# A change to a kernel

A Trainium2 kernel in raw Bass. Each change is traced through the code before it is run; then its result is given, and at the end why.

## The inputs

The reference program's inputs, by name, type and shape:

~~~text
x: float32 [128, 64, 128]
ctx_1024: float32 [128, 64, 128]
_lenS2: int32 [128]
mask_BxS_bf1: bool [128, 64]
L0_attn_WQ: float32 [128, 128]
L0_attn_bQ: float32 [128]
L0_attn_WK: float32 [128, 128]
L0_attn_bK: float32 [128]
L0_attn_WV: float32 [128, 128]
L0_attn_bV: float32 [128]
L0_attn_WO: float32 [8, 128]
L0_attn_bO: float32 [128]
L0_xattn_Wq: float32 [128, 128]
L0_xattn_bq: float32 [128]
L0_xattn_Wk: float32 [128, 128]
L0_xattn_bk: float32 [128]
L0_xattn_Wv: float32 [128, 128]
L0_xattn_bv: float32 [128]
L0_xattn_Wo: float32 [128, 128]
L0_xattn_bo: float32 [128]
L0_ffn_w1: float32 [512, 128]
L0_ffn_conv_w: float32 [512, 1, 3]
L0_ffn_conv_b: float32 [512]
L0_ffn_w2: float32 [128, 512]
L1_attn_Wq: float32 [128, 128]
L1_attn_bq: float32 [128]
L1_attn_Wk: float32 [128, 128]
L1_attn_bk: float32 [128]
L1_attn_Wv: float32 [128, 128]
L1_attn_bv: float32 [128]
L1_attn_Wo: float32 [128, 128]
L1_attn_bo: float32 [128]
L1_attn_gamma: float32 [128]
L1_attn_beta: float32 [128]
L1_xattn_Wq: float32 [128, 128]
L1_xattn_bq: float32 [128]
L1_xattn_Wk: float32 [128, 128]
L1_xattn_bk: float32 [128]
L1_xattn_Wv: float32 [128, 128]
L1_xattn_bv: float32 [128]
L1_xattn_Wf: float32 [128, 128]
L1_xattn_bf: float32 [128]
L1_ffn_router_w: float32 [8, 128]
L1_ffn_gate_proj: float32 [8, 128, 352]
L1_ffn_up_proj: float32 [8, 128, 352]
L1_ffn_down_proj: float32 [8, 352, 128]
L2_attn_ln1_w: float32 [4, 128]
L2_attn_tm_mix_k: float32 [4, 1, 1, 128]
L2_attn_tm_mix_v: float32 [4, 1, 1, 128]
L2_attn_tm_mix_r: float32 [4, 1, 1, 128]
L2_attn_tm_k_w: float32 [4, 128, 128]
L2_attn_tm_v_w: float32 [4, 128, 128]
L2_attn_tm_r_w: float32 [4, 128, 128]
L2_attn_tm_o_w: float32 [4, 128, 128]
L2_attn_time_decay: float32 [4, 128]
L2_attn_time_first: float32 [4, 128]
L2_attn_ln2_w: float32 [4, 128]
L2_attn_cm_mix_k: float32 [4, 1, 1, 128]
L2_attn_cm_mix_r: float32 [4, 1, 1, 128]
L2_attn_cm_k_w: float32 [4, 512, 128]
L2_attn_cm_v_w: float32 [4, 128, 512]
L2_attn_cm_r_w: float32 [4, 128, 128]
L2_attn_lnf_w: float32 [128]
L2_xattn_W: float32 [128, 128]
L2_xattn_b: float32 [128]
L2_ffn_Wg: float32 [128, 8]
L2_ffn_bg: float32 [8]
L2_ffn_W1: float32 [8, 128, 512]
L2_ffn_b1: float32 [8, 512]
L2_ffn_W2: float32 [8, 512, 128]
L2_ffn_b2: float32 [8, 128]
L3_attn_Wq: float32 [128, 128]
L3_attn_bq: float32 [128]
L3_attn_Wk: float32 [128, 128]
L3_attn_bk: float32 [128]
L3_attn_Wv: float32 [128, 128]
L3_attn_bv: float32 [128]
L3_attn_rel_emb: float32 [16, 511]
L3_xattn_Wq1: float32 [128, 512]
L3_xattn_Wk1: float32 [128, 512]
L3_xattn_Wv1: float32 [128, 512]
L3_xattn_Wk2: float32 [128, 512]
L3_xattn_Wv2: float32 [128, 512]
L3_xattn_Wo: float32 [512, 128]
L3_xattn_bo: float32 [128]
L3_ffn_slot_query: float32 [1, 16, 128]
L3_ffn_d_Wq: float32 [128, 128]
L3_ffn_d_Wk: float32 [128, 128]
L3_ffn_d_Wv: float32 [128, 128]
L3_ffn_d_Wo: float32 [128, 128]
L3_ffn_d_bq: float32 [128]
L3_ffn_d_bk: float32 [128]
L3_ffn_d_bv: float32 [128]
L3_ffn_d_bo: float32 [128]
L3_ffn_c_Wq: float32 [128, 128]
L3_ffn_c_Wk: float32 [128, 128]
L3_ffn_c_Wv: float32 [128, 128]
L3_ffn_c_Wo: float32 [128, 128]
L3_ffn_c_bq: float32 [128]
L3_ffn_c_bk: float32 [128]
L3_ffn_c_bv: float32 [128]
L3_ffn_c_bo: float32 [128]
L3_ffn_e_ln_g: float32 [16, 128]
L3_ffn_e_ln_b: float32 [16, 128]
L3_ffn_e_W1: float32 [16, 128, 512]
L3_ffn_e_b1: float32 [16, 512]
L3_ffn_e_Wg: float32 [16, 128, 512]
L3_ffn_e_bg: float32 [16, 512]
L3_ffn_e_W2: float32 [16, 512, 128]
L3_ffn_e_b2: float32 [16, 128]
~~~

## The kernel

This version passes the check below. Parts that the changes do not touch are left out, as marked.

~~~python
from contextlib import ExitStack
import numpy as np
import concourse.bass as bass
from concourse import mybir
F32 = mybir.dt.float32
BF16 = mybir.dt.bfloat16
U8 = mybir.dt.uint8
I32 = mybir.dt.int32
ALU = mybir.AluOpType
ACT = mybir.ActivationFunctionType
AX = mybir.AxisListType.X
P = 128
B, S = 128, 64
T = B * S
H, DH = 16, 8
G = 4
BANK = 512
ROUND = 1.5 * 2.0 ** 23
class Scope:
# ... lines 20 to 27 left out
    def sbs(self, name, shape, dt=F32):
        return [self.sb(f"{name}{u}", shape, dt) for u in range(self.flights)]
# ... lines 30 to 32 left out
    def sem(self, name):
        self.semaphores.append(self.nc.alloc_semaphore(f"{self.name}_{name}"))
        return self.semaphores[-1]
    def sems(self, name):
        return [self.sem(f"{name}{u}") for u in range(self.flights)]
class Early:
# ... lines 39 to 43 left out
    def load(self, sp):
        for n, source in self.source.items():
            sp.dma_start(self.tile[n][:], source).then_inc(self.loaded, 16)
    def wait(self, eng):
        eng.wait_ge(self.loaded, 16 * len(self.tile))
class Norm:
    def __init__(self, s, name, width, k, mean, var, eps, after=None):
        self.width, self.k, self.mean, self.var = width, k, mean, var
        self.eps = k["eps5"] if eps == 1e-5 else k["eps6"]
        self.r = s.sbs(name + "_r", [P, width])
        if after:
            self.xc, self.sq, self.rs = after.xc, after.sq, after.rs
            self.r_ready, self.mean_ready, self.xc_ready = after.r_ready, after.mean_ready, after.xc_ready
            self.sq_ready, self.var_ready, self.ln_ready = after.sq_ready, after.var_ready, after.ln_ready
            self.rs_ready = after.rs_ready
            return
        self.xc = s.sbs(name + "_xc", [P, width])
        self.sq = s.sbs(name + "_sq", [P, width])
        self.rs = s.sbs(name + "_rs", [P, width])
        self.r_ready = s.sems(name + "_r_ready")
        self.mean_ready = s.sems(name + "_mean_ready")
        self.xc_ready = s.sems(name + "_xc_ready")
        self.sq_ready = s.sems(name + "_sq_ready")
        self.var_ready = s.sems(name + "_var_ready")
        self.ln_ready = s.sems(name + "_ln_ready")
        self.rs_ready = s.sems(name + "_rs_ready")
    def pe_mean(self, pe, u, n):
        pe.wait_ge(self.r_ready[u], n)
        pe.matmul(self.mean[u], self.k["avg"][:], self.r[u][:], start=True, stop=True) \
# ... lines 73 to 77 left out
    def act_square(self, act, u, n):
        act.wait_ge(self.xc_ready[u], n)
        act.activation(self.sq[u][:], self.xc[u][:], ACT.Square).then_inc(self.sq_ready[u], 1)
    def pe_var(self, pe, u, n):
        pe.wait_ge(self.sq_ready[u], n)
        pe.matmul(self.var[u], self.k["avg"][:], self.sq[u][:], start=True, stop=True) \
            .then_inc(self.var_ready[u], 1)
    def act_rstd(self, act, u, n):
        act.wait_ge(self.var_ready[u], n)
        act.activation(self.sq[u][:], self.var[u], ACT.Ln, bias=self.eps) \
            .then_inc(self.ln_ready[u], 1)
        act.wait_ge(self.ln_ready[u], n)
        act.activation(self.rs[u][:], self.sq[u][:], ACT.Exp, scale=-0.5).then_inc(self.rs_ready[u], 1)
    def dve_close(self, dve, u, n, dst, closed):
        dve.wait_ge(self.xc_ready[u], n)
        dve.wait_ge(self.rs_ready[u], n)
        dve.tensor_tensor(dst, self.xc[u][:], self.rs[u][:], ALU.mult).then_inc(closed[u], 1)
def beside(*parts):
    steps = [(place, n, step, at) for n, (part, at) in enumerate(parts) for place, step in part]
# ... lines 97 to 107 left out
def staggered(turns, period, *steps):
    for _, j, m in sorted((m * period + place, j, m) for j, (place, _) in enumerate(steps) for m in range(turns)):
        steps[j][1](m)
def interleaved(*groups):
    order = sorted((start + (m - first) * period + place, g, j, m) for g, (first, turns, start, period, steps) in enumerate(groups)
                   for j, (place, _) in enumerate(steps) for m in range(first, first + turns))
    for _, g, j, m in order:
        groups[g][4][j][1](m)
PLACES = {
    "causal": (7.6, {
            "KV": -10.58, "Q": -10.31, "S": -7.29, "B0": -8.46, "B1": -8.20, "T0": -1.85, "T1": -0.97,
# ... lines 119 to 142 stand in the diff
LATER = ("iota", "ticket", "before", "ones", "resets", "dump", "rank")
X_PIECES = 8
OUT_PIECES = 16
def wide_mha(nc, k, name, cross, w, col, scale, at, out_mult=1.0, has_wo=True, add_q=False, bias=None,
# ... lines 147 to 152 stand in the diff
        w_mean, bk, bo, b_in = s.sb("w_mean", [P, 1]), s.sb("bk", [P, 1]), s.sb("bo", [P, 1]), s.sb("b_in", [P, 1])
        wx = s.sb("wx", [P, P]) if add_q else k["center"]
        bias_sb = s.sb("bias", [P, S if causal else 16 * S]) if bias is not None else None
        added = (s.sb("added", [P, S], BF16) if causal else bias_sb) if on_pe else None
        both_rows = s.sb("both_rows", [P, P], BF16 if causal else F32) if on_pe else None
        mask_sb = early.tile["mask"] if rowmask else None
        Qt, Kt = s.sbs("Qt", [P, CT]), s.sbs("Kt", [P, CT])
        Kbd = s.sbs("Kbd", [P, NB, 4, S])
        Vt = s.sbs("Vt", [P, NB // 2, P])
        Vz = s.sbs("Vz", [P, 2, NB, G, 32])
        E = s.sbs("E", [P, 32, S])
        PT = s.sbs("PT", [P, 4, BANK])
# ... lines 165 to 176 stand in the diff
        lz_ready, rz_ready, on_ready, r_ready, sq_ready, ln_ready, rs_ready, closed = (s.sem(x) for x in (
            "lz_ready", "rz_ready", "on_ready", "r_ready", "sq_ready", "ln_ready", "rs_ready", "closed"))
        block = ctx.enter_context(nc.Block())
        xres, cols = k["x"], k["cols"]
        by_bias = [half for half in range(2) if bias is not None and half not in on_pe]
        src = k["ctx"] if cross else xres
        PERIOD, place = at
        def wait_weights(eng):
            if early is None:
# ... lines 186 to 193 left out
        emptied = {"KV": [k_ready, vt_ready], "Q": [q_ready], **{f"T{g}": [pt_ready[g]] for g in range(G)}}
        uses = [(use, t) for _, use, t in sorted((t * PERIOD + place[use], use, t) for use in emptied for t in range(NT))]
        turn_of = {use: n for n, use in enumerate(uses)}
        def bank(use, t):
            return ps[:, 4 + turn_of[use, t] % 2, :]
        def wait_emptied(pe, use, t):
            if turn_of[use, t] >= 2:
# ... lines 201 to 206 stand in the diff
            else:
                act.activation(dst, from_psum, ACT.Ln, bias=eps).then_inc(first, 1)
            act.wait_ge(first, t + 1)
            act.activation(dst, dst, ACT.Exp, scale=power).then_inc(second, 1)
        @block.sync
        def _(sp):
            if early is None:
                for tile, part in zip(W, w):
                    sp.dma_start(tile[:], part).then_inc(loaded, 16)
            if bias is not None and arriving is None:
                sp.dma_start(bias_sb[:], bias).then_inc(bias_loaded, 16)
            if arriving is not None:
                x_loaded, rest_loaded, d = arriving
                for q, piece_loaded in enumerate(x_loaded):
                    c = slice(q * T // X_PIECES, (q + 1) * T // X_PIECES)
# ... lines 222 to 238 stand in the diff
            pool.memset(Vz[1][:], 0.0).then_inc(zeroed, 1)
            pool.wait_ge(zeroed, 1)
            issued = {"kbd": 0, "v": 0}
            def spread_k(t):
                u = t % 2
                if issued["v"]:
                    pool.wait_ge(v_ready, issued["v"])
# ... lines 246 to 253 left out
                issued["kbd"] = t + 1
            def spread_v(t):
# ... lines 256 to 259 left out
                pool.wait_ge(kbd_ready, issued["kbd"])
# ... lines 261 to 268 left out
            staggered(NT, PERIOD, (place["kbd"], spread_k), (place["vz"], spread_v))
        @block.tensor
        def _(pe):
# ... lines 272 to 280 left out
            def keys_values(t):
                wait_emptied(pe, "KV", t)
                if arriving is not None and t * CT % (T // X_PIECES) == 0:
                    pe.wait_ge(arriving[0][t * CT // (T // X_PIECES)], 16)
# ... lines 285 to 293 left out
            def add_bias(half):
                def step(t):
# ... lines 296 to 299 left out
                    for b2 in range(2):
                        g, rows = 2 * half + b2, slice(64 * b2, 64 * b2 + 64)
# ... lines 302 to 353 left out
                m.then_inc(zo_mm, 1)
            def project_out(t):
                pe.wait_ge(on_ready, t + 1)
                if t >= 1:
                    pe.wait_ge(ln_ready if centred else closed, t)
                y = pe.matmul(ps[:, 7, 0:CT], W[3][:] if has_wo else k["center"][:], On[t % 2][:], start=True, stop=centred)
                if not centred:
                    y = pe.matmul(ps[:, 7, 0:CT], wx[:], x_of(t), start=False, stop=True)
# ... lines 362 to 368 stand in the diff
                      (place["ZO"], outputs), (place["y"], project_out), (place["var"], variance))
        def copy_queries(eng):
            def step(t):
                eng.wait_ge(q_mm, t + 1)
                if t >= 2:
                    eng.wait_ge(s_mm, t - 1)
                made = bank("Q", t)[:, 0:CT]
                if rowmask is None:
# ... lines 377 to 393 left out
        def _(act):
# ... lines 395 to 414 left out
            def reciprocal_sums(t):
# ... lines 416 to 418 left out
                log_then_exp(act, rz[t % 2][:], ps[:, 6, 0:CT], lz_ready, rz_ready, t, -1.0)
            def square(t):
                act.wait_ge(y_mm if not centred else r_ready, t + 1)
                if t == 0 and not centred:
                    act.wait_ge(bo_ready, 1)
                if t >= 2:
                    act.wait_ge(var_mm, t - 1)
                if centred:
                    act.activation(sq[t % 2][:], r[t % 2][:], ACT.Square).then_inc(sq_ready, 1)
                else:
# ... lines 429 to 437 stand in the diff
                      (place["z"], reciprocal_sums), (place["sq"], square), (place["ln"], rstd),
                      *([(place["qc"], copy_queries(act))] if rowmask is None else []))
        @block.vector
        def _(dve):
            dve.tensor_scalar(bk[:], column("bk"), scale, None, ALU.mult).then_inc(bk_ready, 1)
            if on_pe:
                dve.wait_ge(bias_loaded, 16)
                if causal:
                    dve.tensor_copy(added[:], bias_sb[:])
                for b2 in range(2):
                    rows = slice(64 * b2, 64 * b2 + 64)
# ... lines 449 to 488 left out
            def subtract(half):
                def step(t):
                    u, rows = t % 2, slice(16 * half, 16 * half + 16)
# ... lines 492 to 504 left out
                dve.wait_ge(rz_ready, t + 1)
                if t >= 2:
                    dve.wait_ge(y_mm, t - 1)
                dve.tensor_tensor(On[t % 2][:], ps[:, 6, CT:2 * CT], rz[t % 2][:], ALU.mult).then_inc(on_ready, 1)
            def residual(t):
                dve.wait_ge(y_mm, t + 1)
                if t >= 2:
                    dve.wait_ge(closed, t - 1)
# ... lines 513 to 519 stand in the diff
                    dve.scalar_tensor_tensor(x_of(t), ps[:, 7, 0:CT], bo[:, 0:1], rs[t % 2][:], ALU.add, ALU.mult) \
                        .then_inc(closed, 1)
            staggered(NT, PERIOD, (place["max0"], row_max(0)), (place["sub0"], subtract(0)), (place["max1"], row_max(1)),
                      (place["sub1"], subtract(1)), (place["norm"], normalise), (place["close"], close),
                      *[(place[f"bias{half}"], add_bias(half)) for half in by_bias],
                      *[(place[f"T{g}c"], copy_turned(dve, g)) for g in by_dve],
                      *([(place["qc"], copy_queries(dve))] if rowmask is not None else []),
                      *([(place["res"], residual)] if centred else []))
def quantised_ffn(nc, k, early):
    CT, NS, HT = 512, 4, 4
    NT, CLOSE_AFTER = T // CT, 5
    with ExitStack() as ctx:
# ... lines 532 to 540 left out
        sq = s.sbs("sq", [P, CT])
        var, rs = s.sb("var", [P, T // P]), s.sb("rs", [P, T // P])
        ps = ctx.enter_context(nc.psum_tensor("L0_ffn_ps", [P, 8, BANK], F32))
# ... lines 544 to 547 left out
        h_mm, c_mid, c_left, c_ready, silu_ready, t3_mm, scale2, aq_half, aq_ready, t4_mm, aT_ready = (s.sems(x) for x in (
            "h_mm", "c_mid", "c_left", "c_ready", "silu_ready", "t3_mm", "scale2", "aq_half", "aq_ready", "t4_mm", "aT_ready"))
        y_mm, r_ready, sq_ready, var_mm, var_ready, ln_ready, rs_ready, wide_mm, closed = (s.sem(x) for x in (
            "y_mm", "r_ready", "sq_ready", "var_mm", "var_ready", "ln_ready", "rs_ready", "wide_mm", "closed"))
# ... lines 552 to 583 left out
        def _(pe):
            def turn_tokens(t):
# ... lines 586 to 590 left out
                if t == 0:
                    pe.wait_ge(w_abs, 2)
                    pe.matmul(ps[:, 0, 0:2], k["avg"][:], wsum[:], start=True, stop=True).then_inc(w_total, 1)
# ... lines 594 to 646 left out
            def variance(t):
                pe.wait_ge(sq_ready, t + 1)
                for j in range(NS):
                    m = pe.matmul(ps[:, 7, j:j + 1], sq[t % 2][:, j * P:(j + 1) * P], k["avg"][:, 0:1], start=True, stop=True)
                m.then_inc(var_mm, 1)
            def widen(t):
                pe.wait_ge(rs_ready, t // 4 + 1)
# ... lines 654 to 656 left out
                for j in range(NS):
                    c0 = NS * t + j
                    m = pe.matmul(ps[:, 7, j * P:(j + 1) * P], rs[:, c0:c0 + 1].to_broadcast([P, P]), ident[:],
# ... lines 660 to 666 left out
        def _(act):
# ... lines 668 to 722 left out
            def square(t):
                act.wait_ge(r_ready, t + 1)
                if t >= 2:
                    act.wait_ge(var_mm, t - 1)
                act.activation(sq[t % 2][:], x_of(t), ACT.Square).then_inc(sq_ready, 1)
            def rstd(t):
                if t % 4 < 3:
                    return
                part = slice(NS * (t - 3), NS * (t + 1))
                act.wait_ge(var_ready, t + 1)
                act.preload_act_table_set("natural_log_exp_and_others")
                act.activation(rs[:, part], var[:, part], ACT.Ln, bias=k["eps5"]).then_inc(ln_ready, 1)
                act.wait_ge(ln_ready, t // 4 + 1)
                act.activation(rs[:, part], rs[:, part], ACT.Exp, scale=-0.5).then_inc(rs_ready, 1)
# ... lines 737 to 742 left out
        def _(dve):
# ... lines 744 to 751 left out
            def token_range(t):
# ... lines 753 to 755 left out
                token_scales(t % 2, 0, slice(0, NS), ps[:, 6, :].rearrange("p (t c) -> p t c", t=NS), scale1, t)
# ... lines 757 to 806 left out
            def hidden_range(half):
                def step(t):
# ... lines 809 to 811 left out
                    token_scales(t % 2, 1, slice(2 * half, 2 * half + 2), pair("t3a" if half == 0 else "t3b", t),
# ... lines 813 to 818 left out
            def keep_variance(t):
                dve.wait_ge(var_mm, t + 1)
                dve.tensor_copy(var[:, NS * t:NS * (t + 1)], ps[:, 7, 0:NS]).then_inc(var_ready, 1)
            def close(t):
                dve.wait_ge(wide_mm, t + 1)
                dve.tensor_tensor(x_of(t), x_of(t), ps[:, 7, :], ALU.mult).then_inc(closed, 1)
            staggered(NT, 14.4, (0.0, lambda t: t and token_range(t)), (6.7, tokens_back), (8.7, copy_tokens),
# ... lines 826 to 828 left out
                      (27.2, hidden_range(1)), (46.6, residual), (51.4, keep_variance), (129.4, close))
def linear_attention(nc, k, early, col):
    CT, NS = 512, 4
    NB, NT = CT // S, T // CT
    with ExitStack() as ctx:
# ... lines 834 to 841 left out
        ps = ctx.enter_context(nc.psum_tensor("L1_attn_ps", [P, 8, BANK], F32))
# ... lines 843 to 864 left out
        def _(pe):
# ... lines 866 to 921 left out
            def variance_a(t):
# ... lines 923 to 925 left out
                pe.matmul(ps[:, 7, :], k["avg"][:], sa[t % 2][:], start=True, stop=True).then_inc(va_mm, 1)
# ... lines 927 to 930 left out
            def variance_b(t):
                pe.wait_ge(sqb_ready, t + 1)
                pe.wait_ge(lna_ready, t + 1)
                pe.matmul(ps[:, 7, :], k["avg"][:], sb[t % 2][:], start=True, stop=True).then_inc(vb_mm, 1)
# ... lines 935 to 938 left out
        def _(act):
# ... lines 940 to 983 left out
            def rstd_b(t):
                act.wait_ge(vb_mm, t + 1)
                act.activation(sb[t % 2][:], ps[:, 7, :], ACT.Ln, bias=k["eps5"]).then_inc(lnb_ready, 1)
# ... lines 987 to 992 left out
        def _(dve):
# ... lines 994 to 1054 left out
            def close(t):
                dve.wait_ge(rsb_ready, t + 1)
                dve.tensor_tensor(x_of(t), rb[t % 2][:], sb[t % 2][:], ALU.mult).then_inc(closed, 1)
            staggered(NT, 10.5, (13.8, low_keys), (12.7, low_queries), (17.5, feature_keys),
                      (19.4, feature_queries), (19.8, add_values), (30.4, mask_pairs),
                      (35.7, residual_a), (42.3, normal), (44.7, residual_b), (62.3, close))
def routed_experts(nc, k, d, name, early, ahead=()):
    gated = name == "L1_ffn"
    NE, NT, RING = 8, T // P, 8
    SLOTS = 2 * NT + NE
    TURNS = SLOTS // RING
# ... lines 1066 to 1069 left out
    CT, NQ, QT = 4 * P, T // (4 * P), 4
    xrows = nc.dram_tensor(name + "_xrows", (T, P), F32, kind="Internal").ap()
    yrows = nc.dram_tensor(name + "_yrows", ((2 * NT + SLOTS) * P, P), F32, kind="Internal").ap()
    with ExitStack() as ctx:
        s = Scope(nc, ctx, name)
        wide = s.sb("wide", [P, P + NE])
# ... lines 1076 to 1080 left out
        iota, ticket, before, total_of, resets, dump, rank = (
            k[x] for x in ("iota", "ticket", "before", "ones", "resets", "dump", "rank"))
# ... lines 1083 to 1087 left out
        place, hi, lo = (s.sb(x, [P, 2 * NT]) for x in ("place", "hi", "lo"))
# ... lines 1089 to 1104 left out
        sq, rs = ([t[:].rearrange("p e j -> p (e j)") for t in free] for free in ((lg, pr, eq), (hot1, hot2, both)))
        ps = s.psum("ps")
        wide_ready, loaded, route, shifted, exp_ready, hot_ready, second_ready, count_mm, hi_ready, row_ready, apart_ready, col_ready = (
            s.sem(x) for x in ("wide_ready", "loaded", "route", "shifted", "exp_ready", "hot_ready", "second_ready",
# ... lines 1109 to 1114 left out
        gu_mm, sg_ready, m_ready, mT_mm, mT_ready = (s.sems(x) for x in (
# ... lines 1116 to 1118 left out
        half_sum, weighed, mixed, xc_mm, sq_ready, var_mm, ln_ready, rs_ready, closed = (s.sem(x) for x in (
            "half_sum", "weighed", "mixed", "xc_mm", "sq_ready", "var_mm", "ln_ready", "rs_ready", "closed"))
# ... lines 1121 to 1126 left out
        def _(sp):
# ... lines 1128 to 1138 left out
            for stage in ahead:
                stage.load(sp)
# ... lines 1141 to 1167 left out
        def _(pe):
            pe.wait_ge(wide_ready, 1)
            for g, js in enumerate(parts3):
                if g >= 4:
                    pe.wait_ge(tok_ready, g - 3)
                for a, j in enumerate(js):
                    r = pe.matmul(ps[0][:, g % 4, a * (P + NE):(a + 1) * (P + NE)], xres[:, j * P:(j + 1) * P], wide[:],
# ... lines 1175 to 1230 left out
            def variance(q):
                pe.wait_ge(sq_ready, q + 1)
                if q >= 4:
                    pe.wait_ge(ln_ready, q - 3)
                pe.matmul(ps[q // 2 % 2][:, 2 + q % 2, :], k["avg"][:], sq[q % 3], start=True, stop=True) \
                    .then_inc(var_mm, 1)
            staggered(NQ, 2.7, (1.4, gather_sum), (5.5, variance))
        @block.scalar
        def _(act):
# ... lines 1240 to 1312 left out
            def square(q):
                act.wait_ge(xc_mm, q + 1)
                act.activation(sq[q % 3], ps[q // 2 % 2][:, q % 2, :], ACT.Square).then_inc(sq_ready, 1)
            def rstd(q):
                act.wait_ge(var_mm, q + 1)
                if q >= 3:
                    act.wait_ge(closed, q - 2)
                act.activation(rs[q % 3], ps[q // 2 % 2][:, 2 + q % 2, :], ACT.Ln, bias=k["eps5"]).then_inc(ln_ready, 1)
                act.wait_ge(ln_ready, q + 1)
                act.activation(rs[q % 3], rs[q % 3], ACT.Exp, scale=-0.5).then_inc(rs_ready, 1)
            staggered(NQ, 2.7, (0, weigh), (3.3, square), (6.4, rstd))
        @block.vector
        def _(dve):
            dve.sem_inc(xT_ready, 1)
            dve.sem_inc(y_ready, 1)
            dve.tensor_copy(wide[:, P:P + NE], k[name + "_router"][:])
            dve.tensor_copy(wide[:, 0:P], ident[:]).then_inc(wide_ready, 1)
# ... lines 1330 to 1390 left out
            for c, own in enumerate((eq, both)):
                dve.wait_ge(chosen, c + 1)
                p = dve.tensor_reduce(place[:, c * NT:(c + 1) * NT], over_experts(own), AX, ALU.add)
            then(p)
            then(dve.tensor_scalar(hi[:], place[:], -63.5, 1.0 / P, ALU.add, ALU.mult))
# ... lines 1396 to 1398 left out
            then(dve.scalar_tensor_tensor(lo[:], hi[:], -float(P), place[:], ALU.mult, ALU.add))
# ... lines 1400 to 1475 left out
            def close(q):
                dve.wait_ge(rs_ready, q + 1)
                dve.tensor_tensor(xres[:, q * CT:(q + 1) * CT], ps[q // 2 % 2][:, q % 2, :], rs[q % 3], ALU.mult) \
                    .then_inc(closed, 1)
            staggered(NQ, 2.7, (0, mix), (8.0, close))
def rwkv(nc, k, d, ahead=()):
    NL, CT = 4, 512
    NT, NB, S1, FT = T // CT, CT // S, S + 1, 4
    TURNS, PERIOD = NL * NT, 17.9
    END, END_PERIOD = TURNS * PERIOD + -1.0, 7.184657726639579
    LOW, GAP, RANGE = -1e38, 40.0, -40.0
    with ExitStack() as ctx:
# ... lines 1488 to 1504 left out
        ps = s.psum("ps")[0]
# ... lines 1506 to 1521 left out
        xres, center, avg, eps = k["x"], k["center"], k["avg"], k["eps5"]
        LOADS = 6
        def at(m):
            l, n = divmod(m, NT)
            return l, slice(n * CT, (n + 1) * CT)
# ... lines 1527 to 1534 left out
        def _(sp):
# ... lines 1536 to 1545 left out
            for stage in ahead:
                stage.load(sp)
        @block.tensor
        def _(pe):
            def variance1(m):
# ... lines 1551 to 1553 left out
                pe.matmul(ps[:, 0, :], avg[:], sqa[:], start=True, stop=True).then_inc(var1_mm, 1)
# ... lines 1555 to 1582 left out
            def variance2(m):
                pe.wait_ge(sq2, m + 1)
                pe.matmul(ps[:, 1, :], avg[:], sqb[:], start=True, stop=True).then_inc(var2_mm, 1)
# ... lines 1586 to 1608 left out
            def centred(m):
# ... lines 1610 to 1625 left out
            def end_variance2(m):
# ... lines 1627 to 1632 left out
                pe.matmul(ps[:, 4, :], avg[:], rmix[:], start=True, stop=True).then_inc(evar2, 1)
            interleaved((0, TURNS, 0, PERIOD, (
# ... lines 1635 to 1637 left out
                            (65.1, lambda m: contract(m, 1)), (70.0, centred))),
                        (TURNS, NT, END, END_PERIOD, ((-1.7, variance1), (11.9, end_sum), (14.7, end_variance2))))
        @block.scalar
        def _(act):
# ... lines 1642 to 1754 left out
            interleaved((0, TURNS, 0, PERIOD, (
# ... lines 1756 to 1762 left out
        def _(pool):
# ... lines 1764 to 1788 left out
            staggered(TURNS, PERIOD, (28.1, numerator), (19.2, denominator), (30.1, denominator_r), (34.9, quotient), (39.3, normal2))
        @block.vector
        def _(dve):
# ... lines 1792 to 1932 left out
            interleaved((0, TURNS, 0, PERIOD, (
# ... lines 1934 to 1938 left out
                        (1, NL - 1, PERIOD, PERIOD, ((-20.1, prepare),)),
                        (TURNS, NT, END, END_PERIOD, ((10.2, normal1), (25.1, end_close))))
def padded_attention(nc, k, d, col, early, ahead):
    CT = 512
    NB, NP, NT, RING = CT // S, CT // P, T // CT, 4
    SCALE = float(P) ** -0.5
    with ExitStack() as ctx:
# ... lines 1946 to 1953 left out
        at, sq, rs = s.sbs("at", [P, CT]), s.sbs("sq", [P, CT]), s.sbs("rs", [P, CT])
        ps = ctx.enter_context(nc.psum_tensor("L2_xattn_ps", [P, 8, BANK], F32))
# ... lines 1956 to 1958 left out
        s_mm, t_mm, o_mm, y_mm, var_mm = (s.sem(x) for x in ("s_mm", "t_mm", "o_mm", "y_mm", "var_mm"))
# ... lines 1960 to 1962 left out
        at_ready, r_ready, sq_ready, ln_ready, rs_ready, closed = (s.sem(x) for x in (
            "at_ready", "r_ready", "sq_ready", "ln_ready", "rs_ready", "closed"))
# ... lines 1965 to 1970 left out
        def _(sp):
            for stage in ahead:
                stage.load(sp)
# ... lines 1974 to 1990 left out
        def _(pe):
# ... lines 1992 to 2030 left out
            def variance(t):
                pe.wait_ge(sq_ready, t + 1)
                if t >= 1:
                    pe.wait_ge(ln_ready, t)
                pe.matmul(ps[:, 6, :], k["avg"][:], sq[t % 2][:], start=True, stop=True).then_inc(var_mm, 1)
# ... lines 2036 to 2038 left out
        def _(act):
# ... lines 2040 to 2056 left out
            def square(t):
                act.wait_ge(r_ready, t + 1)
                if t >= 2:
                    act.wait_ge(var_mm, t - 1)
                act.activation(sq[t % 2][:], x_of(t), ACT.Square).then_inc(sq_ready, 1)
            def rstd(t):
                act.wait_ge(var_mm, t + 1)
                if t >= 2:
                    act.wait_ge(closed, t - 1)
                act.activation(rs[t % 2][:], ps[:, 6, :], ACT.Ln, bias=k["eps5"]).then_inc(ln_ready, 1)
                act.wait_ge(ln_ready, t + 1)
                act.activation(rs[t % 2][:], rs[t % 2][:], ACT.Exp, scale=-0.5).then_inc(rs_ready, 1)
# ... lines 2069 to 2071 left out
        def _(dve):
# ... lines 2073 to 2087 left out
            def make_mask(t):
# ... lines 2089 to 2091 left out
                pairs = slice(t * NP, (t + 1) * NP)
# ... lines 2093 to 2125 left out
            def close(t):
                dve.wait_ge(rs_ready, t + 1)
                dve.wait_ge(sq_ready, t + 1)
                dve.tensor_tensor(x_of(t), x_of(t), rs[t % 2][:], ALU.mult).then_inc(closed, 1)
            staggered(NT, 4.4, (4.2, make_mask), (7.0, add_mask), (8.0, row_max), (8.4, subtract),
                      (9.1, row_sum), (17.1, residual), (25.1, close))
def joint_attention(nc, k, early, col):
    CT, NB, HP, DJ = 256, 4, 4, 64
    INNER = 2 * HP * DJ
    NT = T // CT
    with ExitStack() as ctx:
# ... lines 2137 to 2144 left out
        r, sq, rs = s.sbs("r", [P, CT]), s.sbs("sq", [P, CT]), s.sbs("rs", [P, CT])
        ps = ctx.enter_context(nc.psum_tensor("L3_xattn_ps", [P, 8, BANK], F32))
        wo_sum, wo_ready, bo_mm, bo_ready = (s.sem(x) for x in ("wo_sum", "wo_ready", "bo_mm", "bo_ready"))
        q_mm, k1_mm, k2_mm, v0_mm, v1_mm, o_mm, y_mm, var_mm = (s.sem(x) for x in (
            "q_mm", "k1_mm", "k2_mm", "v0_mm", "v1_mm", "o_mm", "y_mm", "var_mm"))
        q_ready, k1_ready, k2_ready, v0_ready, v1_ready, on_ready = (s.sem(x) for x in (
            "q_ready", "k1_ready", "k2_ready", "v0_ready", "v1_ready", "on_ready"))
        s_mm, max_ready, sub_ready, exp_ready, sum_ready, rz_ready, norm_ready, t_mm, pt_ready = (s.sems(x) for x in (
            "s_mm", "max_ready", "sub_ready", "exp_ready", "sum_ready", "rz_ready", "norm_ready", "t_mm", "pt_ready"))
        r_ready, sq_ready, ln_ready, rs_ready, closed = (s.sem(x) for x in (
            "r_ready", "sq_ready", "ln_ready", "rs_ready", "closed"))
# ... lines 2156 to 2192 left out
        def _(pe):
# ... lines 2194 to 2257 left out
            def project_out(t):
# ... lines 2259 to 2263 left out
                if t >= 2:
                    pe.wait_ge(ln_ready, t - 1)
# ... lines 2266 to 2269 left out
            def variance(t):
                pe.wait_ge(sq_ready, t + 1)
                pe.matmul(ps[:, 6 + t % 2, CT:2 * CT], k["avg"][:], sq[t % 2][:], start=True, stop=True) \
                    .then_inc(var_mm, 1)
# ... lines 2274 to 2281 left out
        def _(act):
# ... lines 2283 to 2313 left out
            def square(t):
                act.wait_ge(r_ready, t + 1)
                if t >= 2:
                    act.wait_ge(var_mm, t - 1)
                act.activation(sq[t % 2][:], r[t % 2][:], ACT.Square).then_inc(sq_ready, 1)
            def log_var(t):
                act.wait_ge(var_mm, t + 1)
                if t >= 2:
                    act.wait_ge(closed, t - 1)
                act.activation(rs[t % 2][:], ps[:, 6 + t % 2, CT:2 * CT], ACT.Ln, bias=k["eps5"]).then_inc(ln_ready, 1)
            def rstd(t):
                act.wait_ge(ln_ready, t + 1)
                act.activation(rs[t % 2][:], rs[t % 2][:], ACT.Exp, scale=-0.5).then_inc(rs_ready, 1)
# ... lines 2327 to 2331 left out
        def _(dve):
# ... lines 2333 to 2395 left out
            def close(t):
                dve.wait_ge(rs_ready, t + 1)
                dve.wait_ge(v1_mm, t + 1)
                dve.tensor_tensor(x_of(t), r[t % 2][:], rs[t % 2][:], ALU.mult).then_inc(closed, 1)
            staggered(NT, 16.6, (10.5, copy_queries), (12.3, copy_values), (16.6, row_max(0)),
                      (17.0, subtract(0)), (17.0, row_max(1)), (22.6, subtract(1)),
                      (23.5, row_sum(0)), (27.7, row_sum(1)), (30.8, copy_turned),
                      (42.8, residual), (45.2, close))
def slot_experts(nc, k, d, col, out, stored):
    CT, NP, NS, NE, FT = 512, 4, 16, 16, 4
    NB, NT, HELD = CT // S, T // CT, 8
# ... lines 2407 to 2430 left out
def slot_gather(nc, k, d, cc, x_of, slots, load_expert, ecol, ecol_loaded):
    CT, NP, NS = 512, 4, 16
    NB, NT, HELD = CT // S, T // CT, 8
    SCALE = DH ** -0.5
    xres, ident = k["x"], k["ident"]
    with ExitStack() as ctx:
# ... lines 2437 to 2447 left out
        ps = ctx.enter_context(nc.psum_tensor("L3_gather_ps", [P, 8, BANK], F32))
# ... lines 2449 to 2556 left out
        def _(dve):
# ... lines 2558 to 2604 left out
            def close(t):
# ... lines 2606 to 2610 left out
            staggered(NT, 7.0, (4.5, row_max), (5.2, subtract), (10.1, row_sum),
                      (23.1, keep_own_heads), (34.7, close))
def slot_mlps(nc, k, slots, load_expert, w, w_loaded, ecol, ecol_loaded, ahead):
    NS, NE, FT, HELD, NQ = 16, 16, 4, 8, 4
    w1, wg, w2 = w
    with ExitStack() as ctx:
        s = Scope(nc, ctx, "L3_mlps")
        hn, rs = s.sb("hn", [P, NS, B]), [s.sb(f"rs{q}", [P, BANK]) for q in range(NQ)]
        h, m = s.sbs("h", [P, B]), s.sbs("m", [P, FT * B])
        up, gt = s.sbs("up", [P, FT * B]), s.sbs("gt", [P, FT * B])
        ps = ctx.enter_context(nc.psum_tensor("L3_mlps_ps", [P, 8, BANK], F32))
        xc_mm, sq_ready, var_mm, ln_ready, rs_ready, hn_ready = (s.sem(x) for x in (
            "xc_mm", "sq_ready", "var_mm", "ln_ready", "rs_ready", "hn_ready"))
        h_ready, up_mm, gate_mm, up_ready, gate_ready, m_ready, y_mm, closed = (s.sem(x) for x in (
            "h_ready", "up_mm", "gate_mm", "up_ready", "gate_ready", "m_ready", "y_mm", "closed"))
# ... lines 2626 to 2629 left out
        def _(sp):
            ahead.load(sp)
# ... lines 2632 to 2635 left out
        def _(pe):
            for q in range(NQ):
                pe.matmul(ps[:, q, :], k["center"][:], flat[:, q * BANK:(q + 1) * BANK], start=True, stop=True).then_inc(xc_mm, 1)
            for q in range(NQ):
                pe.wait_ge(sq_ready, q + 1)
                pe.matmul(ps[:, 4 + q, :], k["avg"][:], rs[q][:], start=True, stop=True).then_inc(var_mm, 1)
# ... lines 2642 to 2663 left out
        def _(act):
            act.preload_act_table_set("natural_log_exp_and_others")
            for q in range(NQ):
                act.wait_ge(xc_mm, q + 1)
                act.activation(rs[q][:], ps[:, q, :], ACT.Square).then_inc(sq_ready, 1)
            for q in range(NQ):
                act.wait_ge(var_mm, q + 1)
                act.activation(rs[q][:], ps[:, 4 + q, :], ACT.Ln, bias=k["eps5"]).then_inc(ln_ready, 1)
            for q in range(NQ):
                act.wait_ge(ln_ready, q + 1)
                act.activation(rs[q][:], rs[q][:], ACT.Exp, scale=-0.5).then_inc(rs_ready, 1)
# ... lines 2675 to 2687 left out
        def _(dve):
            dve.wait_ge(ecol_loaded, 16)
            for q in range(NQ):
                dve.wait_ge(rs_ready, q + 1)
                dve.tensor_tensor(h_flat[:, q * BANK:(q + 1) * BANK], ps[:, q, :], rs[q][:], ALU.mult).then_inc(hn_ready, 1)
# ... lines 2693 to 2705 left out
            def close(e):
# ... lines 2707 to 2709 left out
            staggered(NE, 1, (-1.5, scale), (1.0, product), (1.6, close))
def slot_combine(nc, k, early, cc, x_of, slots, out, stored):
    CT, NP, NS = 512, 4, 16
    NB, NT = CT // S, T // CT
    SCALE = DH ** -0.5
    ident = k["ident"]
    with ExitStack() as ctx:
# ... lines 2717 to 2725 left out
        at, sq, rs = s.sbs("at", [P, CT]), s.sbs("sq", [P, CT]), s.sbs("rs", [P, CT])
        ps = ctx.enter_context(nc.psum_tensor("L3_combine_ps", [P, 8, BANK], F32))
        w_steps, weights, b_mm, b_ready, k2_mm, v2_mm, k2_ready, v2_ready = (s.sem(x) for x in (
            "w_steps", "weights", "b_mm", "b_ready", "k2_mm", "v2_mm", "k2_ready", "v2_ready"))
        q_mm, s_mm, vm_mm, t_mm, o_mm, y_mm, var_mm = (s.sem(x) for x in (
            "q_mm", "s_mm", "vm_mm", "t_mm", "o_mm", "y_mm", "var_mm"))
        kbd_ready, vbd_ready, q_ready, vm_ready, max_ready, sub_ready, exp_ready, sum_ready, rz_ready, p_ready, pt_ready, \
            at_ready, r_ready, sq_ready, ln_ready, rs_ready, closed = (s.sem(x) for x in (
                "kbd_ready", "vbd_ready", "q_ready", "vm_ready", "max_ready", "sub_ready", "exp_ready", "sum_ready", "rz_ready",
                "p_ready", "pt_ready", "at_ready", "r_ready", "sq_ready", "ln_ready", "rs_ready", "closed"))
        block = ctx.enter_context(nc.Block())
        @block.sync
        def _(sp):
            for q in range(OUT_PIECES):
                c = slice(q * T // OUT_PIECES, (q + 1) * T // OUT_PIECES)
# ... lines 2741 to 2767 left out
        def _(pe):
# ... lines 2769 to 2784 left out
            def scores(t):
# ... lines 2786 to 2790 left out
                for bp in range(NP):
                    for b2 in range(2):
                        b = 2 * bp + b2
                        for j in range(2):
                            rows = slice(64 * j, 64 * j + 64)
# ... lines 2796 to 2826 left out
            def project_out(t):
                pe.wait_ge(at_ready, t + 1)
                if t >= 1:
                    pe.wait_ge(ln_ready, t)
                pe.matmul(ps[:, 7, :], W[3][:], at[t % 2][:], start=True, stop=True).then_inc(y_mm, 1)
            def variance(t):
                pe.wait_ge(sq_ready, t + 1)
                pe.matmul(ps[:, 7, :], k["avg"][:], sq[t % 2][:], start=True, stop=True).then_inc(var_mm, 1)
# ... lines 2835 to 2838 left out
        def _(act):
# ... lines 2840 to 2865 left out
            def square(t):
                act.wait_ge(r_ready, t + 1)
                if t >= 2:
                    act.wait_ge(var_mm, t - 1)
                act.activation(sq[t % 2][:], x_of(t), ACT.Square).then_inc(sq_ready, 1)
            def rstd(t):
                act.wait_ge(var_mm, t + 1)
                if t >= 2:
                    act.wait_ge(closed, t - 1)
                act.activation(rs[t % 2][:], ps[:, 7, :], ACT.Ln, bias=k["eps5"]).then_inc(ln_ready, 1)
                act.wait_ge(ln_ready, t + 1)
                act.activation(rs[t % 2][:], rs[t % 2][:], ACT.Exp, scale=-0.5).then_inc(rs_ready, 1)
# ... lines 2878 to 2881 left out
        def _(dve):
# ... lines 2883 to 2925 left out
            def close(t):
                dve.wait_ge(rs_ready, t + 1)
                dve.wait_ge(sq_ready, t + 1)
                dve.tensor_tensor(x_of(t), x_of(t), rs[t % 2][:], ALU.mult).then_inc(closed, 1)
            staggered(NT, 7.8, (18.1, row_max), (19.5, subtract), (23.1, row_sum), (35.5, copy_heads),
                      (41.8, residual), (56.7, close))
def program(nc, d, col, out):
    with ExitStack() as ctx:
        s = Scope(nc, ctx, "main")
        k = {n: s.sb(n, list(d["const_" + n].shape)) for n in FIRST + LATER}
# ... lines 2936 to 2940 left out
        first, rest_loaded = s.sem("first_loads"), s.sem("rest_loaded")
        x_loaded = [s.sem(f"x_loaded{q}") for q in range(X_PIECES)]
        with nc.Block() as block:
            @block.sync
            def _(sp):
                for n in FIRST:
                    sp.dma_start(k[n][:], d["const_" + n]).then_inc(first, 16)
# ... lines 2948 to 2958 left out
        with ExitStack() as front:
# ... lines 2960 to 2968 left out
            wide_mha(nc, k, "L0_attn", False, [d["L0_attn_" + n] for n in ("WQ", "WK", "WV", "WO")],
                c(bq="L0_attn_bQ", bk="L0_attn_bK", bv="L0_attn_bV", bo="L0_attn_bO"),
                DH ** -0.5, PLACES["causal"], out_mult=float(H), bias=d["const_causal"], centred=False,
                arriving=(x_loaded, rest_loaded, d), ahead=(plain, quantised, linear, masked), by_dve=(3,), causal=True, on_pe=(0, 1))
# ... lines 2973 to 3097 left out
~~~

## The check

Each version is built for the chip and then run in the instruction-level simulator with its race detector on. The run must end, and the outputs must be finite and agree with the reference within bounds. A version can fail by a data race, a semaphore race, a deadlock, NaN or inf, wrong values, a read of memory that it has not written, or a refusal by the build. The simulator fills memory that was never written with NaN and refuses most reads of bytes that still belong to an earlier tile.

## Change 1, to the kernel above

~~~diff
--- before.py
+++ after.py
@@ -119,24 +119,24 @@
             "T2": 2.01, "T3": 2.07, "ZO": 4.95, "y": 8.66, "var": 11.27, "max0": -2.89, "sub0": -2.49,
             "max1": -1.02, "sub1": 1.63, "T3c": 4.74, "norm": 9.80, "res": 4.24, "close": 19.78, "kc": -11.33,
             "vc": -10.99, "qc": -9.56, "exp0": -3.24, "T0c": -0.98, "exp1": -0.97, "T1c": 0.31, "T2c": 2.14,
-            "z": 6.10, "sq": 9.55, "ln": 11.29, "kbd": -3.19, "vz": 10.51}),
+            "z": 6.10, "sq": 9.55, "ln": 11.29, "kbd": -3.19, "vz": 10.51, "keep": 12.79, "wide": 12.89}),
     "plain": (7.6, {
             "KV": -5.3, "Q": -3.8, "S": -1.1, "T0": 4.8, "T1": 5.2, "T2": 7.4, "T3": 9.2, "ZO": 10.6,
             "y": 13.8, "var": 17.0, "max0": 1.3, "sub0": 3.9, "max1": 5.5, "sub1": 6.8, "T3c": 10.3,
-            "norm": 15.0, "res": 16.1, "close": 22.7, "kc": -6.5, "vc": -5.8, "qc": -4.2, "exp0": 2.7,
+            "norm": 15.0, "res": 16.1, "close": 24.00, "kc": -6.5, "vc": -5.8, "qc": -4.2, "exp0": 2.7,
             "T0c": 4.4, "exp1": 5.7, "T1c": 6.3, "T2c": 7.8, "z": 10.9, "sq": 14.6, "ln": 16.0, "kbd": 10.8,
-            "vz": 15.3}),
+            "vz": 15.3, "keep": 17.50, "wide": 17.60}),
     "masked": (7.6, {
             "KV": -5.7, "Q": -2.0, "S": -1.1, "T0": 5.0, "T1": 5.2, "T2": 9.1, "T3": 9.2, "ZO": 11.6,
             "y": 13.7, "var": 17.0, "qc": 0.5, "max0": 1.3, "sub0": 4.5, "max1": 5.5, "sub1": 7.3, "T3c": 9.5,
-            "norm": 13.6, "close": 20.0, "kc": -5.8, "vc": -6.0, "exp0": 2.0, "T0c": 4.1, "exp1": 5.7,
-            "T1c": 5.4, "T2c": 7.4, "z": 10.7, "sq": 14.5, "ln": 16.2, "kbd": 12.3, "vz": 12.7}),
+            "norm": 13.6, "close": 24.20, "kc": -5.8, "vc": -6.0, "exp0": 2.0, "T0c": 4.1, "exp1": 5.7,
+            "T1c": 5.4, "T2c": 7.4, "z": 10.7, "sq": 14.5, "ln": 16.2, "kbd": 12.3, "vz": 12.7, "keep": 17.70, "wide": 17.80}),
     "relative": (7.6, {
             "KV": -6.86, "Q": 5.29, "S": 6.49, "B0": 5.95, "bias1": 19.26, "T0": 10.04, "T1": 13.65,
             "T2": 15.85, "T3": 15.39, "ZO": 16.61, "y": 23.14, "var": 28.30, "max0": 14.26, "sub0": 17.78,
             "max1": 19.60, "sub1": 19.96, "T3c": 13.48, "norm": 28.07, "res": 32.34, "close": 36.00,
             "kc": -6.15, "vc": -7.69, "qc": 4.14, "exp0": 8.53, "T0c": 9.90, "exp1": 12.10, "T1c": 12.70,
-            "T2c": 14.24, "z": 16.69, "sq": 22.27, "ln": 27.03, "kbd": 15.49, "vz": 19.39}),
+            "T2c": 14.24, "z": 16.69, "sq": 22.27, "ln": 27.03, "kbd": 15.49, "vz": 19.39, "keep": 28.53, "wide": 28.63}),
 }
 FIRST = ("ident", "avg", "center", "head_of_row", "head_of_col", "misc")
 ROUTERS = ("L1_ffn_router", "L2_ffn_router")
@@ -147,6 +147,8 @@
         rowmask=None, centred=True, arriving=None, early=None, ahead=(), by_dve=(), causal=False, on_pe=()):
     CT = 256
     NB, NT = CT // S, T // CT
+    BAND = CT // 4
+    rows_of = nc.dram_tensor(name + "_rstd", (2, CT), F32, kind="Internal").ap()
     with ExitStack() as ctx:
         s = Scope(nc, ctx, name)
         W = [s.sb(f"w{j}", [P, P]) for j in range(len(w))] if early is None else [early.tile[f"w{j}"] for j in range(len(w))]
@@ -165,12 +167,14 @@
         mx = s.sbs("mx", [P, 32])
         rz, On = s.sbs("rz", [P, CT]), s.sbs("On", [P, CT])
         r, sq, rs = s.sbs("r", [P, CT]), s.sbs("sq", [P, CT]), s.sbs("rs", [P, CT])
+        va = s.sbs("va", [P, BAND])
         ps = ctx.enter_context(nc.psum_tensor(f"{name}_ps", [P, 8, BANK], F32))
         loaded, bias_loaded, zeroed, w_steps, weights, bk_ready, bo_mm, bo_ready = (s.sem(x) for x in (
             "loaded", "bias_loaded", "zeroed", "w_steps", "weights", "bk_ready", "bo_mm", "bo_ready"))
         q_mm, kv_mm, zo_mm, y_mm, var_mm = (s.sem(x) for x in ("q_mm", "kv_mm", "zo_mm", "y_mm", "var_mm"))
         q_ready, k_ready, kbd_ready, vt_ready, v_ready = (s.sem(x) for x in (
             "q_ready", "k_ready", "kbd_ready", "vt_ready", "v_ready"))
+        kept, wide_ready = s.sem("kept"), s.sem("wide_ready")
         s_mm, added_ready = s.sem("s_mm"), s.sem("added_ready")
         biased, max_ready, sub_ready, exp_ready = (s.sems(x) for x in ("biased", "max_ready", "sub_ready", "exp_ready"))
         t_mm, pt_ready = ([s.sem(f"{x}{g}") for g in range(G)] for x in ("t_mm", "pt_ready"))
@@ -201,6 +205,8 @@
                 last, at = uses[turn_of[use, t] - 2]
                 for reader in emptied[last]:
                     pe.wait_ge(reader, at + 1)
+        def narrow(t):
+            return t < NT - 2
         def log_then_exp(act, dst, from_psum, first, second, t, power, eps=None):
             if eps is None:
                 act.activation(dst, from_psum, ACT.Ln).then_inc(first, 1)
@@ -222,17 +228,35 @@
                     sp.dma_start(xres[:, c], d["xT"][:, c]).then_inc(piece_loaded, 16)
                     if q == 0:
                         sp.dma_start(bias_sb[:], bias).then_inc(bias_loaded, 16)
-                for n in LATER:
-                    sp.dma_start(k[n][:], d["const_" + n]).then_inc(rest_loaded, 16)
-                for q in range(4):
-                    c = slice(q * T // 4, (q + 1) * T // 4)
+            def load_later(t):
+                if arriving is not None and t == 1:
+                    for n in LATER:
+                        sp.dma_start(k[n][:], d["const_" + n]).then_inc(rest_loaded, 16)
+                    for n in ROUTERS:
+                        sp.dma_start(k[n][:], d[n]).then_inc(rest_loaded, 16)
+                    sp.dma_start(k["L2_ffn_bg"][:], d["L2_ffn_bg"].to_broadcast([P, 8])).then_inc(rest_loaded, 16)
+                if arriving is not None and 2 <= t < 6:
+                    c = slice((t - 2) * T // 4, (t - 1) * T // 4)
                     sp.dma_start(k["ctx"][:, c], d["ctxT"][:, c]).then_inc(rest_loaded, 16)
-                for n in ROUTERS:
-                    sp.dma_start(k[n][:], d[n]).then_inc(rest_loaded, 16)
-                sp.dma_start(k["L2_ffn_bg"][:], d["L2_ffn_bg"].to_broadcast([P, 8])).then_inc(rest_loaded, 16)
+                if t == 6:
+                    for stage in ahead:
+                        stage.load(sp)
+            def keep_rows(t):
+                load_later(t)
+                if narrow(t):
+                    sp.wait_ge(rs_ready, t + 1)
+                    if t >= 2:
+                        sp.wait_ge(wide_ready, 16 * (t - 1))
+                    sp.dma_start(rows_of[t % 2:t % 2 + 1, :].rearrange("o (j c) -> (o j) c", j=4), va[t % 2][0:P:32, :]).then_inc(kept, 16)
+            def spread_rows(t):
+                if narrow(t):
+                    sp.wait_ge(kept, 16 * (t + 1))
+                    if t >= 2:
+                        sp.wait_ge(closed, t - 1)
+                    sp.dma_start(rs[t % 2][:], rows_of[t % 2:t % 2 + 1, :].to_broadcast([P, CT])).then_inc(wide_ready, 16)
+            staggered(NT, PERIOD, (place["keep"], keep_rows), (place["wide"], spread_rows))
+            if arriving is not None:
                 sp.wait_ge(rest_loaded, 16 * (len(LATER) + 4 + len(ROUTERS) + 1))
-            for stage in ahead:
-                stage.load(sp)
         @block.gpsimd
         def _(pool):
             pool.memset(Vz[0][:], 0.0)
@@ -362,7 +386,13 @@
                 y.then_inc(y_mm, 1)
             def variance(t):
                 pe.wait_ge(sq_ready, t + 1)
-                pe.matmul(ps[:, 7, CT:2 * CT], k["avg"][:], sq[t % 2][:], start=True, stop=True).then_inc(var_mm, 1)
+                if narrow(t):
+                    for j in range(4):
+                        v = pe.matmul(ps[32 * j:32 * j + 32, 7, CT:CT + BAND], k["avg"][:, 0:32],
+                                      sq[t % 2][:, j * BAND:(j + 1) * BAND], start=True, stop=True)
+                else:
+                    v = pe.matmul(ps[:, 7, CT:2 * CT], k["avg"][:], sq[t % 2][:], start=True, stop=True)
+                v.then_inc(var_mm, 1)
             staggered(NT, PERIOD, (place["KV"], keys_values), (place["Q"], queries), (place["S"], scores),
                       *[(place[f"B{half}"], add_bias(half)) for half in on_pe],
                       *[(place[f"T{g}"], transposes(g)) for g in range(G)],
@@ -429,9 +459,13 @@
                     act.activation(sq[t % 2][:], ps[:, 7, 0:CT], ACT.Square, bias=bo[:]).then_inc(sq_ready, 1)
             def rstd(t):
                 act.wait_ge(var_mm, t + 1)
-                if t >= 2:
+                if narrow(t):
+                    if t >= 2:
+                        act.wait_ge(kept, 16 * (t - 1))
+                    log_then_exp(act, va[t % 2][:], ps[:, 7, CT:CT + BAND], ln_ready, rs_ready, t, -0.5, k["eps5"])
+                else:
                     act.wait_ge(closed, t - 1)
-                log_then_exp(act, rs[t % 2][:], ps[:, 7, CT:2 * CT], ln_ready, rs_ready, t, -0.5, k["eps5"])
+                    log_then_exp(act, rs[t % 2][:], ps[:, 7, CT:2 * CT], ln_ready, rs_ready, t, -0.5, k["eps5"])
             staggered(NT, PERIOD, (place["kc"], copy_k), (place["vc"], copy_v), (place["exp0"], exponentials(0)),
                       (place["exp1"], exponentials(1)),
                       *[(place[f"T{g}c"], copy_turned(act, g)) for g in range(G) if g not in by_dve],
@@ -513,7 +547,10 @@
                 dve.scalar_tensor_tensor(r[t % 2][:], ps[:, 7, 0:CT], bo[:, 0:1], x_of(t), ALU.add, ALU.add) \
                     .then_inc(r_ready, 1)
             def close(t):
-                dve.wait_ge(rs_ready, t + 1)
+                if narrow(t):
+                    dve.wait_ge(wide_ready, 16 * (t + 1))
+                else:
+                    dve.wait_ge(rs_ready, t + 1)
                 if centred:
                     dve.tensor_tensor(x_of(t), r[t % 2][:], rs[t % 2][:], ALU.mult).then_inc(closed, 1)
                 else:
~~~

### Trace

1. The hunks, in order:
   - `PLACES`: all four tables gain "keep" and "wide". In "plain", "close" goes from 22.7 to 24.00. In "masked", "close" goes from 20.0 to 24.20. "causal" stays at 19.78 and "relative" at 36.00.
   - `wide_mha` head: `BAND` = 64 and an Internal DRAM tensor `rows_of`, (2, 256) F32.
   - Allocations: `va`, two tiles of [128, 64] F32; semaphores `kept` and `wide_ready`; helper `narrow(t)`, true for t < 30 because NT = 8192/256 = 32.
   - sync queue: constant, router and context loads move to t = 1 and t = 2..5, and the `ahead` loads to t = 6. New `keep_rows` and `spread_rows` pass 4x64 values through DRAM and back into `rs[t % 2]`.
   - PE `variance`: four matmuls of 32 output partitions each, in bank 7, columns 256..319.
   - ACT `rstd`: writes `va` when narrow, else `rs`.
   - DVE `close`: waits on `wide_ready` when narrow, else on `rs_ready`.

2. Legality of the matmuls. The stationary operand is `k["avg"][:, 0:32]`, [128, 32]; the moving one is [128, 64]; the output is [32, 64] at partitions 0, 32, 64, 96. The Trainium skill's tensor engine page allows column tiles at exactly those starts. Does `start=True` four times in one bank harm a sum? The PSUM page puts the zero region at bank x quadrant and says only bits are cleared. The y group in columns 0..255 has already stopped, since `square` needs `y_mm`. All 128 rows of the 64 columns are written before ACT reads them. This closes.

3. Data layout. Partition 32j of `va` holds tokens 64j..64j+63. `va[t % 2][0:P:32, :]` is 4x64, and the rearranged row of `rows_of` is also 4x64. The read back is [1, 256] broadcast to [128, 256], the shape of `rs`. The DMA steps partitions in dim 0 only. The values are right. SBUF growth is 512 bytes a partition, which is small.

4. Reuse of `va`. `rstd(t)` waits `kept >= 16*(t-1)`, so keeps 0..t-2 have read it. For t=2 that is 16, and for t=29 it is 448. On `rows_of`, `keep_rows(t)` waits `wide_ready >= 16*(t-1)` before overwriting slot t % 2, and `spread_rows(t)` waits `kept >= 16*(t+1)`. On `rs`, `spread_rows(t)` waits `closed >= t-1`, which covers the reader of t-2. At t=30, ACT waits `closed >= 29`, so close(28) has finished with slot 0. These close.

5. Shared DMA counts. `kept`: the queue waits for keep(t) before it issues keep(t+1), so one is in flight. `wide_ready`: can spread(t+1) be in flight with spread(t)? Uncentred stages have `pe.wait_ge(ln_ready if centred else closed, t)`. There project_out(t+1) waits for close(t), hence for spread(t), and rs_ready(t+2) follows from it, so the spreads are ordered. In "relative", close(t) at 36.00 precedes residual(t+1) at 39.94 on DVE, which orders them too if it is centred. In "plain", residual(t+1) is at 23.7, before close(t) at 24.00. If "plain" is centred, two spreads may be in flight and the wait for 16*(t+1) could be met by a mixture. Its call is left out, so this stays a possible semaphore race.

6. Moved "close" places. In an uncentred stage, project_out(t+1) on PE blocks until close(t) has run on DVE. So nothing ahead of close(t) on DVE may need a PE step behind project_out(t+1). "causal": y(t+1) = 16.26 and close(t) = 19.78. Among the DVE steps near it are max0(t+2) at 12.31, sub1(t+2) at 16.83, norm(t+1) at 17.40 and max0(t+3) at 19.91, the last one after close. S(t+2) at 7.91 and ZO(t+1) at 12.55 are ahead of 16.26. No cycle.

7. "plain", if uncentred: y(t+1) = 21.4, close(t) = 24.00, max0(t+3) = 1.3 + 22.8 = 24.1, after close. S(t+3) = 21.7 is behind y(t+1), but its consumer comes after close. No cycle, by 0.1. If centred, project_out waits for `ln_ready`, which ACT supplies without close(t).

8. "masked". Is it uncentred? Its table has no "res", and `(place["res"], residual)` is evaluated whenever `centred` is true, which would raise a missing key. So it is uncentred, and its project_out waits on `closed`. With t = 0:
   - PE: project_out(1) at 7.6 + 13.7 = 21.3, waiting `closed >= 1`.
   - PE: scores(3) at 22.8 - 1.1 = 21.7, behind it.
   - DVE: row_max(0)(3) at 22.8 + 1.3 = 24.1.
   - DVE: close(0) at 24.20, behind it.

9. Does the ring close? `staggered` sorts by m * period + place, so the issue order on each queue is as listed. row_max(0) for trip 3 must have trip 3's scores; its body is left out, but it takes the maxima of what `scores(3)` writes, and can only wait for that matmul's increment. scores(3) cannot issue while PE sits in project_out(1). project_out(1) needs close(0), which DVE reaches only after row_max(0)(3). The ring is PE project_out(1) -> DVE close(0) -> DVE row_max(0)(3) -> PE scores(3) -> PE project_out(1).

10. Was that ring in the earlier version? Close(0) was at 20.0, ahead of 24.1, and its own needs were rs_ready from var(0) at 17.0, ahead of 21.3. So it was free. The extra 4.2 puts close(0) behind max0(3). Another DVE step, qc(3) at 23.3, needs Q(3) at 20.8, ahead of 21.3, so it adds no ring.

11. The sync queue. `load_later` runs before the rs_ready wait and has no wait of its own. The final `rest_loaded` total is LATER (7) + 4 + routers (2) + 1, the same DMAs as before. All are issued by t = 5, and `ahead` at t = 6 < 32. No wait there feeds the ring.

12. Weighing. The masked ring is certain on every schedule, since it is made of program order and two waits, project_out(1)'s for close(0) and row_max(0)(3)'s for scores(3). The possible `wide_ready` mixture in "plain" would come in an earlier stage, but needs "plain" to be centred and a detector that treats same-queue DMAs as unordered. The forecast is a hang in the masked attention stage, with PE in project_out(1) and DVE in row_max for trip 3.

Verdict before the run: it deadlocks (chance of passing: 6 in 100).

### Result

The version failed with a semaphore race.

~~~text
SemaphoreRace: SP (I-6215) increments semaphore 134:L0_xattn_wide_ready from 16 to 32 and is not ordered after DVE (I-11380)'s wait for it >= 16, which can be met by SP (I-6211) (incremented it to 16) and also by this update: on hardware the wait may pass after either.
~~~

## Trying a fix

Step 5 found this: the increment from 16 to 32 is SP's spread_rows(1), and DVE's wait for 16 is close(0)'s. One wide_ready semaphore per slot mends it and keep_rows' wait. Steps 8 to 10 also hold, so "masked" close moves below 24.1.

~~~diff
--- before.py
+++ after.py
@@ -130,5 +130,5 @@
             "KV": -5.7, "Q": -2.0, "S": -1.1, "T0": 5.0, "T1": 5.2, "T2": 9.1, "T3": 9.2, "ZO": 11.6,
             "y": 13.7, "var": 17.0, "qc": 0.5, "max0": 1.3, "sub0": 4.5, "max1": 5.5, "sub1": 7.3, "T3c": 9.5,
-            "norm": 13.6, "close": 24.20, "kc": -5.8, "vc": -6.0, "exp0": 2.0, "T0c": 4.1, "exp1": 5.7,
+            "norm": 13.6, "close": 24.00, "kc": -5.8, "vc": -6.0, "exp0": 2.0, "T0c": 4.1, "exp1": 5.7,
             "T1c": 5.4, "T2c": 7.4, "z": 10.7, "sq": 14.5, "ln": 16.2, "kbd": 12.3, "vz": 12.7, "keep": 17.70, "wide": 17.80}),
     "relative": (7.6, {
@@ -175,5 +175,5 @@
         q_ready, k_ready, kbd_ready, vt_ready, v_ready = (s.sem(x) for x in (
             "q_ready", "k_ready", "kbd_ready", "vt_ready", "v_ready"))
-        kept, wide_ready = s.sem("kept"), s.sem("wide_ready")
+        kept, wide_ready = s.sem("kept"), s.sems("wide_ready")
         s_mm, added_ready = s.sem("s_mm"), s.sem("added_ready")
         biased, max_ready, sub_ready, exp_ready = (s.sems(x) for x in ("biased", "max_ready", "sub_ready", "exp_ready"))
@@ -247,5 +247,5 @@
                     sp.wait_ge(rs_ready, t + 1)
                     if t >= 2:
-                        sp.wait_ge(wide_ready, 16 * (t - 1))
+                        sp.wait_ge(wide_ready[t % 2], 16 * (t // 2))
                     sp.dma_start(rows_of[t % 2:t % 2 + 1, :].rearrange("o (j c) -> (o j) c", j=4), va[t % 2][0:P:32, :]).then_inc(kept, 16)
             def spread_rows(t):
@@ -254,5 +254,5 @@
                     if t >= 2:
                         sp.wait_ge(closed, t - 1)
-                    sp.dma_start(rs[t % 2][:], rows_of[t % 2:t % 2 + 1, :].to_broadcast([P, CT])).then_inc(wide_ready, 16)
+                    sp.dma_start(rs[t % 2][:], rows_of[t % 2:t % 2 + 1, :].to_broadcast([P, CT])).then_inc(wide_ready[t % 2], 16)
             staggered(NT, PERIOD, (place["keep"], keep_rows), (place["wide"], spread_rows))
             if arriving is not None:
@@ -549,5 +549,5 @@
             def close(t):
                 if narrow(t):
-                    dve.wait_ge(wide_ready, 16 * (t + 1))
+                    dve.wait_ge(wide_ready[t % 2], 16 * (t // 2 + 1))
                 else:
                     dve.wait_ge(rs_ready, t + 1)
~~~

spread_rows(t + 2), the next increment of a slot's semaphore, waits for close(t), so it follows that slot's DVE wait; SP program order covers keep_rows. Masked close(0) at 24.00 precedes row_max(0)(3) at 24.1, breaking the ring. One more semaphore per stage is a small cost. Remaining risk lies in the left-out bodies, which may tie steps between 20.0 and 24.0 to later PE or ACT work, and in stages not yet reached. Chance of passing: 85 in 100.

The patched version passed the check.

The pass confirms that one `wide_ready` per slot cures the race; the patched version was not run on a chip. "plain" keeps 24.00 and both spreads may still be in flight; only 0.20 of the "masked" move is given up. No run tested that hunk alone, so the ring is not proven: "Steps 8 to 10 also hold" rests on the left-out wait in `row_max`. The shared `kept` needs no change, since keep_rows(t+1) is issued after spread_rows(t)'s wait.

## Why change 1 failed

The deciding rule is on the Trainium skill's DMA page: each engine posts its own +1, so two DMAs in flight on one semaphore can fill a count of 16 between them. On a chip close(0) could multiply by an `rs[0]` that has not fully landed, so the harm is real. Before the change, `close` waited for `rs_ready`, which ACT alone raised in order, and `rs` was not filled by a DMA.

The trace in hindsight. Step 5 found the pair but left it as "a possible semaphore race", and step 12 made it depend on "a detector that treats same-queue DMAs as unordered". The DMA page says completion is not FIFO per issuing engine. The signature has `centred=True` by default, and "plain" has "res", both consistent with a centred stage. The call of `L0_xattn` is left out, so that it takes "plain" and is centred is an inference; the reported race supports it, since an uncentred stage orders its spreads through `closed`. Step 4 closed the reuse of `rows_of` on `wide_ready >= 16*(t-1)`, but spread(t-2) and spread(t-1) can fill that count between them in such a stage, so that closure was false.

Step 12 also ranked badly: it noted that "plain" comes earlier, yet put the masked ring first. `L0_attn` is `centred=False`, so its spreads are ordered through `closed`.

The places in step 8 recount correctly (21.3, 21.7, 24.1, 24.20), and the ring is likely a real second fault. Step 12's "certain on every schedule" still claims more than the printed lines bear out, because the wait in `row_max` is left out.

To carry over. When DMAs of successive trips share one counting semaphore, check that something orders trip t+1's issue after the consumer's wait for trip t, or after all of trip t's increments have arrived. Moving that consumer later in a static schedule can remove the only such edge.
